# Decoder layer with self-attention, context attention and expert-routed feed-forward

A Trainium2 kernel in raw Bass, and a series of changes to it. Each change is traced through the code, then its result is given.

The kernel runs two blocks in sequence. The first walks the batch in groups of four streams: SP loads `xt` and the context, PE multiplies operands split into a high and a low part, and ACT, GpSimd and VectorE share the softmax, normalisation and splitting work. Each group's result `x1` is stored to `x2_dram`. The second block reads `x2_dram` in groups of 512 tokens, alternates between the two buffers of `x2t` and `cw_wide`, routes the tokens over eight experts plus a shared one, and stores the sum to `out`. Explicit semaphores, whose counts grow with the group index, order all engines and DMAs.

## The inputs

The reference program's inputs, by name, type and shape:

~~~text
x: float32 [32, 112, 256]
ctx_1024: float32 [32, 375, 256]
L0_attn_norm_w: float32 [256]
L0_attn_norm_b: float32 [256]
L0_attn_qkv_w: float32 [768, 256]
L0_attn_qkv_b: float32 [768]
L0_attn_proj_w: float32 [256, 256]
L0_attn_proj_b: float32 [256]
L0_xattn_w_cq: float32 [256]
L0_xattn_b_cq: float32 []
L0_xattn_w_c: float32 [256]
L0_xattn_b_c: float32 []
L0_xattn_w_q: float32 [256]
L0_xattn_b_q: float32 []
L0_xattn_W_l: float32 [256, 1024]
L0_xattn_b_l: float32 [256]
L0_ffn_gate_w: float32 [8, 256]
L0_ffn_correction_bias: float32 [8]
L0_ffn_Wg: float32 [8, 256, 128]
L0_ffn_Wu: float32 [8, 256, 128]
L0_ffn_Wd: float32 [8, 128, 256]
L0_ffn_Wg_s: float32 [256, 128]
L0_ffn_Wu_s: float32 [256, 128]
L0_ffn_Wd_s: float32 [128, 256]
~~~

## The kernel

This version passes the check below. Parts that the changes do not touch are left out, as marked.

~~~python
from contextlib import ExitStack
import numpy as np
import concourse.bass as bass
from concourse import mybir
F32 = mybir.dt.float32
F32R = mybir.dt.float32r
ALU = mybir.AluOpType
ACT = mybir.ActivationFunctionType
AX = mybir.AxisListType.X
P = 128
STREAMS = 4
LN_EPS = 1e-5
NEXP = 8
EXPERT_SCALE = 2.5
ROUTE_TINY = 1e-20
FFN_TOKENS = 512
FFN_TILES = FFN_TOKENS // P
def f32(ap):
    return ap.bitcast(F32)
def decoder_layer(nc, x, ctx, ctx_t, norm_w, norm_b, qkv_wt, qk_b, v_b, proj_wt, proj_b, w_cq, b_cq, w_c, b_c,
                  w_q, b_q, wl_t, b_l, gate_t, corr, wg, wu, wd, wg_s, wu_s, wd_s, ident_in, tri8_in,
                  tri4_in, diag_in, out):
    B, L, D = x.shape
    S = ctx.shape[1]
    KB = D // P
    I = wg.shape[2]
    G = STREAMS
    NGRP = B // G
    SB = 125
    NSB = S // SB
    SP_ = S + S % 2
    TOK = G * L
    ATT_SCALE = float(1.0 / np.sqrt(L))
    NT = B * L
    NG2 = NT // FFN_TOKENS
    NE = NEXP + 1
    assert D == 256 and I == P and NSB * SB == S and NG2 * FFN_TOKENS == NT and NG2 % 2 == 1
    x2_dram = nc.dram_tensor("x2_scratch", (NT, D), F32, kind="Internal").ap()
    cw_dram = nc.dram_tensor("cw_scratch", (2, NEXP, FFN_TOKENS), F32, kind="Internal").ap()
    def mm3(pe, dst, a_hi, a_lo, b_hi, b_lo, first, last, **kw):
        pe.matmul(dst, a_lo, b_hi, start=first, stop=False, **kw)
        pe.matmul(dst, a_hi, b_lo, start=False, stop=False, **kw)
        return pe.matmul(dst, a_hi, b_hi, start=False, stop=last, **kw)
    outer = ExitStack()
    with outer:
        bank = [outer.enter_context(nc.psum_tensor(f"bank{n}", [P, 512], F32)) for n in range(8)]
        ident = outer.enter_context(nc.sbuf_tensor("ident", [P, P], F32))
        held = outer.enter_context(nc.sbuf_tensor("held", [P, 1 + STREAMS], F32))
        x2_st = outer.enter_context(nc.semaphore("x2_stored"))
        with ExitStack() as c1:
            def sb(name, shape, dt=F32):
                return c1.enter_context(nc.sbuf_tensor(name, shape, dt))
            def sem(name):
                return c1.enter_context(nc.semaphore(name))
            v_bank = bank[4:6]
            m_bank = bank[6]
            ctxf = sb("ctxf", [P, G, NSB, D])
            tmp_all = sb("tmp", [P, G, 512])
            staging = ctxf[:, :, :, :].rearrange("p g b d -> p (g b d)")
# ... lines 60 to 126 left out
            t_a, a_hi_ok, a_lo_ok = sem("a_transposed"), sem("a_hi_ready"), sem("a_lo_ready")
            c2q_mm, c2q_ok, x3_ok = sem("c2q_product"), sem("c2q_copied"), sem("c_c2q_ready")
            t_x, x_hi_ok, x_lo_ok = sem("x23_transposed"), sem("x23_hi_ready"), sem("x23_lo_ready")
            t_m, mneg_ok, mexp_ok, minv_ok, mrow_ok = sem("m_transposed"), sem("m_max"), sem("m_exp"), sem("m_inv_sum"), sem("b_att_rows")
            t_b, b4_ok, bm_ok, q2c_mm, q2cr_ok = sem("b_att_transposed"), sem("b_att_columns"), sem("b_att_masked"), sem("q2c_product"), sem("q2c_rows")
            t_q, q2c_ok, x4_ok, x4_hi_ok, x4_lo_ok = sem("q2c_transposed"), sem("q2c_ready"), sem("x4_ready"), sem("x4_hi_ready"), sem("x4_lo_ready")
            z_mm, x2_ok = sem("z_product"), sem("x2_ready")
            smx_raw, smx2_raw, b_sum_ok = sem("scores_max_raw"), sem("sim_max_raw"), sem("b_sum_ready")
            NSETUP = 15
            x_tiles = x.rearrange("b t d -> t b d")
            x2_tiles = x2_dram.rearrange("(b t) d -> t b d", t=L)
            LN1_STEPS = 10
            block = c1.enter_context(nc.Block())
            @block.sync
            def _(sp):
                sp.dma_start(xt[:, :, :], x_tiles[:, 0:G, :]).then_inc(x_in, 16)
                sp.dma_start(ident[:, :], ident_in).then_inc(w_in, 16)
                sp.dma_start(nw[:, :], norm_w).then_inc(w_in, 16)
                sp.dma_start(nb[:, :], norm_b).then_inc(w_in, 16)
                sp.dma_start(wqkv_f[:, :, :], qkv_wt.rearrange("(k p) n -> p k n", p=P)).then_inc(w_in, 16)
                sp.dma_start(qk_bias0[:, :], qk_b.partition_broadcast(L)).then_inc(w_in, 16)
                sp.dma_start(v_bias0[:, :], v_b).then_inc(w_in, 16)
                sp.dma_start(wp_f[:, :, :], proj_wt.rearrange("(k p) n -> p k n", p=P)).then_inc(w_in, 16)
                sp.dma_start(wl_f[:, :, :], wl_t.rearrange("(k p) n -> p k n", p=P)).then_inc(w_in, 16)
                sp.dma_start(pb_wide[:, :], proj_b.partition_broadcast(L)).then_inc(w_in, 16)
                sp.dma_start(bl_wide[:, :], b_l.partition_broadcast(L)).then_inc(w_in, 16)
                sp.dma_start(wc_wide[:, :], w_c.partition_broadcast(L)).then_inc(w_in, 16)
                sp.dma_start(wcq[:, :], w_cq).then_inc(w_in, 16)
                sp.dma_start(wq[:, :], w_q).then_inc(w_in, 16)
                sp.dma_start(diag[:, :, :], diag_in.partition_broadcast(L)).then_inc(w_in, 16)
                for n, b in enumerate((b_cq, b_c, b_q)):
                    sp.dma_start(b3[:, n:n + 1], b.partition_broadcast(L)).then_inc(w_in, 16)
                def group(i, last):
                    batch = sp.snap(G * i)
                    for j in range(G):
                        if j == 0:
                            sp.wait_ge(cx_lo_ok, G * i)
                            sp.wait_ge(w_in, 16)
                        sp.dma_start(ctxtf[:, j, :, :], ctx_t[bass.ds(batch + j, 1)].rearrange("o (k p) s -> p (o k) s", p=P)).then_inc(cx_in[j], 16)
                        sp.dma_start(ctxf[0:SB, j, :, :], ctx[bass.ds(batch + j, 1)].rearrange("o (k p) d -> p (o k) d", p=SB)).then_inc(cx_in[j], 16)
                    if not last:
                        sp.wait_ge(hh_ok, G * (i + 1))
                        sp.wait_ge(res0_ok, G * (i + 1))
                        sp.wait_ge(w_in, 16)
                        sp.dma_start(xt[:, :, :], x_tiles[:, bass.ds(batch + G, G), :]).then_inc(x_in, 16)
                    sp.wait_ge(x2_ok, G * (i + 1))
                    sp.wait_ge(w_in, 16)
                    sp.dma_start(x2_tiles[:, bass.ds(batch, G), :], x1[:, :, :]).then_inc(x2_st, 16)
                sp.wait_ge(w_split, 2 * (KB + 2))
                sp.wait_ge(bias_mm, 1)
                with sp.Fori(0, NGRP - 1) as i:
                    group(i, False)
                group(NGRP - 1, True)
                sp.wait_ge(x2_st, 16 * NGRP)
            @block.tensor
            def _(pe):
                pe.wait_ge(wide, 1)
                for k in range(KB):
                    pe.matmul(m_bank[0:L, :], nb_wide[:, k, :], wqkv_f[:, k, 0:2 * D], start=(k == 0), stop=(k == KB - 1))
                for half in range(KB):
# ... lines 187 to 192 left out
                def group(i):
                    ev = [G * i + j + 1 for j in range(G)]
                    for j in range(G):
                        pe.wait_ge(hh_ok, ev[j])
                        pe.wait_ge(x2_ok, G * i)
                        for k in range(KB):
                            last = pe.transpose(bank[j][:, k * L:(k + 1) * L], hh[:, j, k * P:(k + 1) * P], ident[0:L, 0:L])
                        last.then_inc(t_h, 1)
                    for j in range(G):
                        pe.wait_ge(h_lo_ok, ev[j])
# ... lines 203 to 242 left out
                    for j in range(G):
                        pe.wait_ge(cw_lo_ok, ev[j])
                        pe.wait_ge(c_lo_ok, ev[j])
                        pe.wait_ge(cx_lo_ok, ev[j])
                        for k in range(KB):
                            last = mm3(pe, bank[j][0:L, 0:SP_], cw_hi[:, j, k, :], cw_lo[:, j, k, :], ctxt_hi[:, j, k, :],
# ... lines 249 to 257 left out
                    for j in range(G):
                        pe.wait_ge(a_lo_ok, ev[j])
                        for b in range(NSB):
                            t = slice(b * L, (b + 1) * L)
                            last = mm3(pe, bank[j][0:L, 0:D], op_hi[j][0:SB, t], op_lo[j][0:SB, t], ctx_hi[:, j, b, :],
                                       ctx_lo[:, j, b, :], b == 0, b == NSB - 1)
                        last.then_inc(c2q_mm, 1)
                    for j in range(2):
                        if j == 0:
# ... lines 267 to 307 left out
            def _(act):
                def residual(g):
                    act.wait_ge(x_in, 16 * (g + 1))
                    act.wait_ge(ln1_step, LN1_STEPS * (g + 1))
                    act.wait_ge(x1_ok, G * g)
                    for j in range(G):
                        act.activation(res[:, j, :], xt[:, j, :], ACT.Identity, bias=ln1[:, 9, j:j + 1],
                                       scale=ln1[:, 7, j:j + 1]).then_inc(res0_ok, 1)
                def context_hi(i, j):
                    act.wait_ge(cx_in[j], 32 * (i + 1))
                    act.wait_ge(c2q_mm, G * i)
                    act.activation(ctxt_hi[:, j, :, 0:S], ctxtf[:, j, :, :], ACT.Copy)
                    act.activation(ctx_hi[:, j, :, :], ctxf[0:SB, j, :, :], ACT.Copy).then_inc(cx_hi_ok, 1)
                def group(i, last):
                    ev = [G * i + j + 1 for j in range(G)]
                    for j in range(G):
                        act.wait_ge(t_h, ev[j])
                        act.activation(h_hi[:, :, j * L:(j + 1) * L], bank[j][:, 0:KB * L].rearrange("p (k t) -> p k t", k=KB),
                                       ACT.Copy).then_inc(h_hi_ok, 1)
                    context_hi(i, 0)
                    for j in range(G):
                        act.wait_ge(qk_f_ok, ev[j])
                        act.activation(op_hi[j][0:L, :], tmp[j][0:L, :], ACT.Copy).then_inc(qk_hi_ok, 1)
                    for half in range(KB):
                        act.wait_ge(v_mm, KB * i + half + 1)
                        act.activation(v_hi[:, half, :], v_bank[half][:, 0:TOK], ACT.Identity,
                                       bias=v_bias[:, half:half + 1]).then_inc(v_hi_ok, 1)
                    context_hi(i, 1)
                    for j in range(G):
                        act.wait_ge(smx_ok, ev[j])
                        for half in range(KB):
                            n = slice(half * D, (half + 1) * D)
                            e = act.activation(tmp[j][:, n], bank[j][:, n], ACT.Exp, bias=smx[:, j, half:half + 1], scale=ATT_SCALE,
                                               accum_out=ssum[:, j, half:half + 1])
                        e.then_inc(exp_ok, 1)
                    for j in range(G):
                        act.wait_ge(w_f_ok, ev[j])
                        act.activation(op_hi[j][:, :], tmp[j][:, :], ACT.Copy).then_inc(w_hi_ok, 1)
                    context_hi(i, 2)
                    for j in range(G):
                        act.wait_ge(g_mm, ev[j])
                        act.activation(op_hi[j][:, :], bank[j][:, :], ACT.Copy).then_inc(g_hi_ok, 1)
                    context_hi(i, 3)
                    for j in range(G):
                        act.wait_ge(t_c, ev[j])
                        tc = bank[j][:, 0:KB * L].rearrange("p (k t) -> p k t", k=KB)
                        act.activation(ct[:, j, :, :], tc, ACT.Copy).then_inc(ct_ok, 1)
                        act.activation(c_hi[:, j, :, :], tc, ACT.Copy).then_inc(c_hi_ok, 1)
                    for j in range(G):
                        act.wait_ge(ctw_ok, ev[j])
                        act.activation(cw_hi[:, j, :, :], ctw[:, j, :, :], ACT.Copy).then_inc(cw_hi_ok, 1)
                    for j in range(G):
                        act.wait_ge(smx2_ok, ev[j])
                        act.activation(tmp[j][0:L, 0:S], bank[j][0:L, 0:S], ACT.Exp, bias=smx2[:, j:j + 1],
                                       accum_out=ssum2[:, j:j + 1]).then_inc(exp2_ok, 1)
                    for j in range(G):
                        act.wait_ge(t_a, ev[j])
                        act.activation(op_hi[j][0:SB, 0:NSB * L], bank[j][0:SB, 0:NSB * L], ACT.Copy).then_inc(a_hi_ok, 1)
                    act.wait_ge(mneg_ok, i + 1)
                    act.activation(mexp[:, :], m_bank[0:G, 0:L], ACT.Exp, bias=mneg[:, :], accum_out=msum[:, :]).then_inc(mexp_ok, 1)
                    for j in range(G):
                        act.wait_ge(c2q_mm, ev[j])
                        act.activation(tmp[j][0:L, 0:D], bank[j][0:L, 0:D], ACT.Copy).then_inc(c2q_ok, 1)
                    for j in range(G):
                        act.wait_ge(t_x, ev[j])
                        act.activation(op_hi[j][:, 0:2 * KB * L], bank[j][:, 0:2 * KB * L], ACT.Copy).then_inc(x_hi_ok, 1)
                    act.wait_ge(x4_ok, i + 1)
                    act.activation(x4_hi[:, :, :, :], x4[:, :, :, :], ACT.Copy).then_inc(x4_hi_ok, 1)
                    if not last:
                        residual(i + 1)
                residual(0)
                act.wait_ge(bias_ok, 2)
                with act.Fori(0, NGRP - 1) as i:
                    group(i, False)
                group(NGRP - 1, True)
            @block.gpsimd
            def _(pool):
                def ln1_scalars(g):
                    pool.wait_ge(mv1_ok, G * (g + 1))
                    pool.wait_ge(res0_ok, G * g)
                    pool.wait_ge(hh_ok, G * g)
                    mean, var = mv1[:, :, 0], mv1[:, :, 1]
                    row = [ln1[:, n, :] for n in range(10)]
                    done = [0]
                    def step(ins):
                        done[0] += 1
                        ins.then_inc(ln1_step, 1)
                        if done[0] < LN1_STEPS:
                            pool.wait_ge(ln1_step, LN1_STEPS * g + done[0])
                    step(pool.tensor_tensor(row[0], var, eps[:, :], ALU.add))
                    step(pool.tensor_tensor(row[1], row[0], mhalf[:, :], ALU.pow))
                    step(pool.tensor_tensor(row[2], var, row[1], ALU.mult))
                    step(pool.tensor_tensor(row[3], row[2], row[1], ALU.mult))
                    step(pool.tensor_tensor(row[4], row[3], eps[:, :], ALU.add))
                    step(pool.tensor_tensor(row[5], row[4], mhalf[:, :], ALU.pow))
                    step(pool.tensor_tensor(row[6], row[5], row[1], ALU.mult))
                    step(pool.tensor_tensor(row[7], row[1], one[:, :], ALU.add))
                    step(pool.tensor_tensor(row[8], mean, row[1], ALU.mult))
                    step(pool.tensor_tensor(row[9], row[8], mone[:, :], ALU.mult))
                def residual_bias(g):
                    for j in range(G):
                        pool.wait_ge(res0_ok, G * g + j + 1)
                        pool.tensor_tensor(res[:, j, :], res[:, j, :], pb_wide[:, :], ALU.add).then_inc(res_ok, 1)
                def context_lo(i, j):
                    pool.wait_ge(cx_hi_ok, G * i + j + 1)
                    pool.tensor_tensor(ctxt_lo[:, j, :, 0:S], ctxtf[:, j, :, :], f32(ctxt_hi[:, j, :, 0:S]), ALU.subtract)
                    pool.tensor_tensor(ctx_lo[:, j, :, :], ctxf[0:SB, j, :, :], f32(ctx_hi[:, j, :, :]), ALU.subtract).then_inc(cx_lo_ok, 1)
                def group(i, last):
                    ev = [G * i + j + 1 for j in range(G)]
                    for j in range(G):
                        pool.wait_ge(qk_hi_ok, ev[j])
                        pool.tensor_tensor(op_lo[j][0:L, :], tmp[j][0:L, :], f32(op_hi[j][0:L, :]), ALU.subtract).then_inc(qk_lo_ok, 1)
                    context_lo(i, 0)
                    context_lo(i, 1)
                    context_lo(i, 2)
                    context_lo(i, 3)
                    if not last:
                        ln1_scalars(i + 1)
                    for j in range(G):
                        pool.wait_ge(mv2_ok, ev[j])
                        pool.tensor_tensor(r2a[:, j:j + 1], mv2[:, j, 1:2], eps[:, j:j + 1], ALU.add).then_inc(r2a_ok, 1)
                        pool.wait_ge(r2a_ok, ev[j])
                        pool.tensor_tensor(r2[:, j:j + 1], r2a[:, j:j + 1], mhalf[:, j:j + 1], ALU.pow).then_inc(r2_ok, 1)
                    for j in range(G):
                        pool.wait_ge(ct_ok, ev[j])
                        pool.tensor_tensor(pheld[:, j:j + 1], one[:, 0:1], one[:, 0:1], ALU.add)
                        for k in range(KB):
                            w = pool.tensor_scalar(ctw[:, j, k, :], ct[:, j, k, :], wcq[:, k:k + 1], wq[:, k:k + 1], ALU.mult, ALU.add)
                        w.then_inc(ctw_ok, 1)
                    for j in range(G):
                        pool.wait_ge(c_ok, ev[j])
                        pool.tensor_tensor(x1[:, j, :], x1[:, j, :], bl_wide[:, :], ALU.add).then_inc(x1b_ok, 1)
                    if not last:
                        residual_bias(i + 1)
                pool.wait_ge(w_in, 16 * (NSETUP + 2))
                pool.wait_ge(consts, 6)
                ln1_scalars(0)
                residual_bias(0)
                with pool.Fori(0, NGRP - 1) as i:
                    group(i, False)
                group(NGRP - 1, True)
            @block.vector
            def _(dve):
                def ln1_moments(g):
                    dve.wait_ge(x_in, 16 * (g + 1))
                    dve.wait_ge(ln1_step, LN1_STEPS * g)
                    for j in range(G):
                        dve.bn_stats(st1[:, j, :], xt[:, j, :]).then_inc(st1_ok, 1)
                    dve.wait_ge(st1_ok, G * (g + 1))
                    dve.tensor_copy(held[0:L, 0:1], mhalf[:, 0:1])
                    for j in range(G):
                        dve.bn_aggr(mv1[:, j, :], st1[:, j, :]).then_inc(mv1_ok, 1)
                def normalise_h(g):
                    dve.wait_ge(ln1_step, LN1_STEPS * (g + 1))
                    dve.wait_ge(t_h, G * g)
                    for j in range(G):
                        dve.tensor_scalar(hh[:, j, :], xt[:, j, :], mv1[:, j, 0:1], ln1[:, 6, j:j + 1], ALU.subtract,
                                          ALU.mult).then_inc(hh_ok, 1)
                def group(i, last):
                    ev = [G * i + j + 1 for j in range(G)]
                    for j in range(G):
# ... lines 469 to 472 left out
                    for j in range(G):
                        dve.wait_ge(qk_mm, ev[j])
                        dve.tensor_tensor(tmp[j][0:L, :], bank[j][0:L, :], qk_bias[:, :], ALU.add).then_inc(qk_f_ok, 1)
                    for half in range(KB):
                        dve.wait_ge(v_hi_ok, KB * i + half + 1)
                        dve.scalar_tensor_tensor(v_lo[:, half, :], v_bank[half][:, 0:TOK], v_bias[:, half:half + 1],
                                                 f32(v_hi[:, half, :]), ALU.add, ALU.subtract).then_inc(v_lo_ok, 1)
                    for j in range(G):
                        dve.wait_ge(sc_mm, ev[j])
                        dve.reduce_max(ssum[:, j, :], bank[j][:, :].rearrange("p (h k) -> p h k", h=KB), AX).then_inc(smx_raw, 1)
                        dve.wait_ge(smx_raw, ev[j])
                        dve.tensor_scalar(smx[:, j, :], ssum[:, j, :], -ATT_SCALE, None, ALU.mult).then_inc(smx_ok, 1)
                    for j in range(G):
                        dve.wait_ge(exp_ok, ev[j])
# ... lines 487 to 492 left out
                    for j in range(G):
                        dve.wait_ge(w_hi_ok, ev[j])
                        dve.tensor_tensor(op_lo[j][:, :], tmp[j][:, :], f32(op_hi[j][:, :]), ALU.subtract).then_inc(w_lo_ok, 1)
                    if not last:
                        ln1_moments(i + 1)
                    for j in range(G):
                        dve.wait_ge(g_hi_ok, ev[j])
                        dve.tensor_tensor(op_lo[j][:, :], bank[j][:, :], f32(op_hi[j][:, :]), ALU.subtract).then_inc(g_lo_ok, 1)
                    dve.wait_ge(res_ok, G * (i + 1))
                    dve.wait_ge(x2_st, 16 * i)
                    for j in range(G):
                        dve.wait_ge(ao_mm, ev[j])
                        dve.tensor_tensor(x1[:, j, :], bank[j][0:L, 0:D], res[:, j, :], ALU.add).then_inc(x1_ok, 1)
                        dve.wait_ge(x1_ok, ev[j])
                        dve.bn_stats(st2[:, j, :], x1[:, j, :]).then_inc(st2_ok, 1)
                        dve.wait_ge(st2_ok, ev[j])
                        dve.tensor_copy(held[0:L, 1 + j:2 + j], mhalf[:, 0:1])
                        dve.bn_aggr(mv2[:, j, :], st2[:, j, :]).then_inc(mv2_ok, 1)
                    for j in range(G):
                        dve.wait_ge(r2_ok, ev[j])
                        dve.wait_ge(mv2_ok, ev[j])
                        dve.tensor_scalar(c[:, j, :], x1[:, j, :], mv2[:, j, 0:1], r2[:, j:j + 1], ALU.subtract, ALU.mult).then_inc(c_ok, 1)
                    for j in range(G):
                        dve.wait_ge(c_hi_ok, ev[j])
                        dve.tensor_tensor(c_lo[:, j, :, :], bank[j][:, 0:KB * L].rearrange("p (k t) -> p k t", k=KB),
                                          f32(c_hi[:, j, :, :]), ALU.subtract).then_inc(c_lo_ok, 1)
                        dve.wait_ge(c_ok, ev[j])
                        if j:
                            dve.wait_ge(rdot_ok, ev[j - 1])
                        else:
                            dve.wait_ge(rdot_ok, G * i)
                        dve.scalar_tensor_tensor(cwc[:, :], c[:, j, :], 1.0, wc_wide[:, :], ALU.mult, ALU.mult,
                                                 accum_out=rdot[:, j:j + 1]).then_inc(rdot_ok, 1)
                    for j in range(G):
                        dve.wait_ge(cw_hi_ok, ev[j])
                        dve.tensor_tensor(cw_lo[:, j, :, :], ctw[:, j, :, :], f32(cw_hi[:, j, :, :]), ALU.subtract).then_inc(cw_lo_ok, 1)
                    for j in range(G):
# ... lines 530 to 532 left out
                        dve.scalar_tensor_tensor(m4[:, j:j + 1], ssum2[:, j:j + 1], b_sum[:, 0:1], rdot[:, j:j + 1], ALU.add,
                                                 ALU.add).then_inc(m4_ok, 1)
                        dve.tensor_scalar(smx2[:, j:j + 1], ssum2[:, j:j + 1], -1.0, None, ALU.mult).then_inc(smx2_ok, 1)
                    for j in range(G):
                        dve.wait_ge(exp2_ok, ev[j])
                        dve.reciprocal(sinv2[:, j:j + 1], ssum2[:, j:j + 1]).then_inc(sinv2_ok, 1)
                        dve.wait_ge(sinv2_ok, ev[j])
                        dve.tensor_scalar(tmp[j][0:L, 0:S], tmp[j][0:L, 0:S], sinv2[:, j:j + 1], None, ALU.mult).then_inc(a_f_ok, 1)
                    dve.wait_ge(t_m, i + 1)
                    dve.reduce_max(mneg[:, :], m_bank[0:G, 0:L], AX, negate=True).then_inc(mneg_ok, 1)
                    for j in range(G):
                        dve.wait_ge(a_hi_ok, ev[j])
# ... lines 545 to 548 left out
                    dve.wait_ge(minv_ok, i + 1)
                    dve.tensor_scalar(mrow[:, :], mexp[:, :], minv[:, 0:1], None, ALU.mult).then_inc(mrow_ok, 1)
                    for j in range(G):
                        dve.wait_ge(c2q_ok, ev[j])
# ... lines 553 to 576 left out
                    for j in range(G):
                        dve.wait_ge(z_mm, ev[j])
                        dve.wait_ge(x1b_ok, ev[j])
                        dve.tensor_tensor(x1[:, j, :], bank[j][0:L, 0:D], x1[:, j, :], ALU.add).then_inc(x2_ok, 1)
                dve.memset(mhalf[:, :], -0.5).then_inc(consts, 1)
                dve.memset(eps[:, :], LN_EPS).then_inc(consts, 1)
                dve.memset(one[:, :], 1.0).then_inc(consts, 1)
                dve.memset(mone[:, :], -1.0).then_inc(consts, 1)
                dve.memset(f32(ctxt_hi[:, :, :, S:SP_]), 0.0).then_inc(consts, 1)
                dve.memset(f32(ctxt_lo[:, :, :, S:SP_]), 0.0).then_inc(consts, 1)
                dve.wait_ge(consts, 6)
                ln1_moments(0)
                dve.wait_ge(w_in, 16 * (NSETUP + 2))
                dve.tensor_copy(nb_wide[:, :, :], nb[:, :].unsqueeze(2).to_broadcast([P, KB, L])).then_inc(wide, 1)
                normalise_h(0)
                for k in range(KB):
                    dve.tensor_scalar(wqkv_hi[:, k, :], wqkv_f[:, k, :], nw[:, k:k + 1], None, ALU.mult).then_inc(w_split, 1)
                dve.tensor_copy(wp_hi[:, :, :], wp_f[:, :, :]).then_inc(w_split, 1)
                dve.tensor_copy(wl_hi[:, :, :], wl_f[:, :, :]).then_inc(w_split, 1)
# ... lines 596 to 603 left out
                dve.wait_ge(bias_mm, 1)
                dve.tensor_tensor(qk_bias[:, :], m_bank[0:L, :], qk_bias0[:, :], ALU.add).then_inc(bias_ok, 1)
                dve.tensor_tensor(v_bias[:, :], v_bank[0][:, 0:KB], v_bias0[:, :], ALU.add).then_inc(bias_ok, 1)
                dve.wait_ge(bias_ok, 2)
                with dve.Fori(0, NGRP - 1) as i:
                    group(i, False)
                group(NGRP - 1, True)
        with ExitStack() as c2:
            def sb(name, shape, dt=F32):
                return c2.enter_context(nc.sbuf_tensor(name, shape, dt))
            def sem(name):
                return c2.enter_context(nc.semaphore(name))
            T = FFN_TILES
            g_bank, u_bank, y_bank, h_bank = bank[0:2], bank[2:4], bank[4:6], bank[6:8]
            ORDER = [NEXP] + list(range(NEXP))
# ... lines 619 to 653 left out
            t_cw, cwt_ok, cw_st, cw_in = sem("cw_transposed"), sem("cw_copied"), sem("cw_stored"), sem("cw_in")
            gu_mm, sg_ok, sgw_ok, af_ok, a_hi_ok, a_lo_ok = sem("gate_up_product"), sem("silu_ready"), sem("silu_weighted"), sem("act_ready"), sem("act_hi"), sem("act_lo")
            y_mm, out_ok = sem("down_product"), sem("out_ready")
            x2_g = x2_dram.rearrange("(t p) d -> p t d", p=P)
            out_g = out.rearrange("b l d -> (b l) d").rearrange("(t p) d -> p t d", p=P)
            ROUTE_STEPS = 23
            block = c2.enter_context(nc.Block())
            @block.sync
            def _(sp):
                def load_x2(g, p):
                    if not (isinstance(g, int) and g < 2):
                        sp.wait_ge(out_st, 16 * (g - 1))
                        sp.wait_ge(x2_in, 16)
                    sp.dma_start(x2t[p][:, :, :], x2_g[:, bass.ds(T * g, T), :]).then_inc(x2_in, 16)
                def spread_cw(g, p):
                    sp.wait_ge(cwt_ok, g + 1)
                    sp.dma_start(cw_dram[p], cwt[:, :]).then_inc(cw_st, 16)
                    sp.wait_ge(cw_st, 16 * (g + 1))
                    sp.dma_start(cw_wide[p][:, :, :], cw_dram[p].partition_broadcast(P)).then_inc(cw_in, 16)
                def store(g, p):
                    sp.wait_ge(out_ok, 2 * (g + 1))
                    sp.wait_ge(x2_in, 16)
                    sp.dma_start(out_g[:, bass.ds(T * g, T), :], x2t[p][:, :, :]).then_inc(out_st, 16)
                load_x2(0, 0)
                sp.dma_start(corr_w[:, :], corr.partition_broadcast(P)).then_inc(wk_in, 16)
                sp.dma_start(tri8[:, :, :], tri8_in.partition_broadcast(P)).then_inc(wk_in, 16)
                sp.dma_start(tri4[:, :, :], tri4_in.partition_broadcast(P)).then_inc(wk_in, 16)
                sp.dma_start(gate_f[:, :, :], gate_t.rearrange("(k p) n -> p k n", p=P)).then_inc(wk_in, 16)
                for e in ORDER:
                    for half, (w, ws) in enumerate(((wg, wg_s), (wu, wu_s))):
                        src = ws if e == NEXP else w[e]
                        sp.dma_start(wgu_f[:, e, half, :, :], src.rearrange("(k p) n -> p k n", p=P)).then_inc(wx_in[e], 16)
                    sp.dma_start(wd_f[:, e, :], wd_s if e == NEXP else wd[e]).then_inc(wx_in[e], 16)
                spread_cw(0, 0)
                with sp.Fori(0, NG2 // 2) as it:
                    for p in range(2):
                        load_x2(2 * it + p + 1, 1 - p)
                        spread_cw(2 * it + p + 1, 1 - p)
                        store(2 * it + p, p)
                store(NG2 - 1, 0)
                sp.wait_ge(out_st, 16 * NG2)
            @block.tensor
            def _(pe):
                def turn_h3(g):
                    pe.wait_ge(h3_ok, T * (g + 1))
# ... lines 699 to 708 left out
                def turn_logits(g):
                    for t in range(T):
                        last = pe.transpose(h_bank[1][:, t * 2 * NEXP:(t + 1) * 2 * NEXP], lgt[:, t * P:(t + 1) * P],
                                            ident[0:2 * NEXP, 0:2 * NEXP])
                    last.then_inc(t_lg, 1)
                def turn_cw(g):
                    pe.wait_ge(route, ROUTE_STEPS * (g + 1))
                    for t in range(T):
                        last = pe.transpose(h_bank[0][0:NEXP, t * P:(t + 1) * P], cw[:, t, :], ident[:, :])
                    last.then_inc(t_cw, 1)
# ... lines 719 to 740 left out
                def group(g, p, last):
                    gate_up(g, p, 0)
                    for n in range(1, NE):
                        if n == 3 and not last:
                            pe.wait_ge(lgt_ok, g + 2)
                        gate_up(g, p, n)
                        down(g, p, n - 1)
                        if not last:
                            if n == 1:
                                turn_h3(g + 1)
                            if n == 2:
                                logits(g + 1, 1 - p)
                            if n == 3:
                                turn_logits(g + 1)
                            if n == 5:
                                turn_cw(g + 1)
                    down(g, p, NE - 1)
# ... lines 758 to 770 left out
            def _(act):
                def h3_high(g, p):
                    for k in range(KB):
                        act.wait_ge(t_h3, KB * g + k + 1)
                        act.activation(h3_hi[p][:, k, :], h_bank[k][:, :], ACT.Copy).then_inc(h3_hi_ok, 1)
                def copy_logits(g):
                    act.wait_ge(lg_mm, g + 1)
                    act.activation(lgt[:, :], h_bank[0][0:2 * NEXP, :], ACT.Copy).then_inc(lgt_ok, 1)
                def exp_logits(g):
                    act.wait_ge(lg_ok, g + 1)
                    act.activation(den[:, :, :], lg[:, :, :], ACT.Exp, scale=-1.0).then_inc(eneg_ok, 1)
                def copy_cw(g):
                    act.wait_ge(t_cw, g + 1)
                    act.wait_ge(cw_st, 16 * g)
                    act.activation(cwt[:, :], h_bank[0][0:NEXP, :], ACT.Copy).then_inc(cwt_ok, 1)
                def expert(g, p, n):
                    b = (p + n) % 2
                    act.wait_ge(gu_mm, 2 * (NE * g + n) + 1)
                    act.activation(sg[b][:, :], g_bank[b][:, :], ACT.Silu).then_inc(sg_ok, 1)
                def act_high(g, p, n):
                    b = (p + n) % 2
                    act.wait_ge(af_ok, NE * g + n + 1)
                    act.activation(a_hi[b][:, :], af[b][:, :], ACT.Copy).then_inc(a_hi_ok, 1)
                def group(g, p, last):
                    expert(g, p, 0)
                    for n in range(1, NE):
                        expert(g, p, n)
                        act_high(g, p, n - 1)
                        if not last:
                            if n == 1:
                                h3_high(g + 1, 1 - p)
                            if n == 2:
                                copy_logits(g + 1)
                            if n == 3:
                                exp_logits(g + 1)
                            if n == 5:
                                copy_cw(g + 1)
                    act_high(g, p, NE - 1)
                h3_high(0, 0)
                copy_logits(0)
                exp_logits(0)
                copy_cw(0)
                with act.Fori(0, NG2 // 2) as it:
                    group(2 * it, 0, False)
                    group(2 * it + 1, 1, False)
                group(NG2 - 1, 0, True)
            @block.gpsimd
            def _(pool):
                def rstd(g):
                    pool.wait_ge(mv3_ok, T * (g + 1))
                    pool.wait_ge(h3_ok, T * g)
                    pool.tensor_tensor(r3a[:, :], mv3[:, :, 1], eps2[:, :], ALU.add).then_inc(r3a_ok, 1)
                    pool.wait_ge(r3a_ok, g + 1)
                    pool.tensor_tensor(r3[:, :], r3a[:, :], mhalf2[:, :], ALU.pow).then_inc(r3_ok, 1)
                def expert(g, p, n):
                    b = (p + n) % 2
                    pool.wait_ge(sg_ok, NE * g + n + 1)
                    if n == 1:
                        pool.wait_ge(cw_in, 16 * (g + 1))
                    pool.tensor_tensor(sg[b][:, :], sg[b][:, :], cw_wide[p][:, ORDER[n], :], ALU.mult).then_inc(sgw_ok, 1)
                def group(g, p, last):
                    if not last:
                        rstd(g + 1)
                    for n in range(1, NE):
                        expert(g, p, n)
                pool.wait_ge(half_ok, 2)
                rstd(0)
                with pool.Fori(0, NG2 // 2) as it:
                    group(2 * it, 0, False)
                    group(2 * it + 1, 1, False)
                group(NG2 - 1, 0, True)
            @block.vector
            def _(dve):
                def moments(g, p):
                    dve.wait_ge(x2_in, 16 * (g + 1))
                    dve.wait_ge(r3_ok, g)
                    for t in range(T):
                        dve.bn_stats(st3[:, t, :], x2t[p][:, t, :]).then_inc(st3_ok, 1)
                    dve.wait_ge(st3_ok, T * (g + 1))
                    dve.tensor_copy(held[:, 0:1], mhalf2[:, 0:1])
                    for t in range(T):
                        dve.bn_aggr(mv3[:, t, :], st3[:, t, :]).then_inc(mv3_ok, 1)
                def normalise(g, p):
                    dve.wait_ge(r3_ok, g + 1)
                    dve.wait_ge(mv3_ok, T * (g + 1))
                    dve.wait_ge(t_h3, KB * g)
                    for t in range(T):
                        dve.tensor_scalar(h3[:, t, :], x2t[p][:, t, :], mv3[:, t, 0:1], r3[:, t:t + 1], ALU.subtract,
                                          ALU.mult).then_inc(h3_ok, 1)
                def h3_low(g, p):
                    for k in range(KB):
                        dve.wait_ge(h3_hi_ok, KB * g + k + 1)
                        dve.tensor_tensor(h3_lo[p][:, k, :], h_bank[k][:, :], f32(h3_hi[p][:, k, :]), ALU.subtract).then_inc(h3_lo_ok, 1)
                def sum_logits(g):
                    dve.wait_ge(t_lg, g + 1)
                    dve.tensor_copy(lg2[:, :, :], h_bank[1][:, 0:T * 2 * NEXP].rearrange("p (t n) -> p t n", t=T)).then_inc(lg2_ok, 1)
                    dve.wait_ge(lg2_ok, g + 1)
                    dve.tensor_tensor(lg[:, :, :], lg2[:, :, 0:NEXP], lg2[:, :, NEXP:2 * NEXP], ALU.add).then_inc(lg_ok, 1)
                def routing(g):
                    done = [0]
                    def step(ins):
                        done[0] += 1
                        ins.then_inc(route, 1)
                        dve.wait_ge(route, ROUTE_STEPS * g + done[0])
                    def pairs(a, n, axis):
                        return a.unsqueeze(axis).to_broadcast([P, T, n, n])
# ... lines 877 to 907 left out
                def product(g, p, n):
# ... lines 909 to 912 left out
                    else:
                        dve.wait_ge(sgw_ok, NEXP * g + n)
                    dve.tensor_tensor(af[b][:, :], u_bank[b][:, :], sg[b][:, :], ALU.mult).then_inc(af_ok, 1)
                def act_low(g, p, n):
                    b = (p + n) % 2
                    dve.wait_ge(a_hi_ok, NE * g + n + 1)
                    dve.tensor_tensor(a_lo[b][:, :], af[b][:, :], f32(a_hi[b][:, :]), ALU.subtract).then_inc(a_lo_ok, 1)
                def finish(g, p):
                    dve.wait_ge(y_mm, g + 1)
                    for q in range(2):
                        x2q = x2t[p][:, 2 * q:2 * q + 2, :]
                        dve.tensor_tensor(x2q, y_bank[q][:, :].rearrange("p (t d) -> p t d", t=2), x2q, ALU.add).then_inc(out_ok, 1)
                def group(g, p, last):
                    if not last:
                        moments(g + 1, 1 - p)
                    product(g, p, 0)
                    if not last:
                        normalise(g + 1, 1 - p)
                    for n in range(1, NE):
                        product(g, p, n)
                        act_low(g, p, n - 1)
                        if not last:
                            if n == 1:
                                h3_low(g + 1, 1 - p)
                            if n == 3:
                                sum_logits(g + 1)
                            if n == 4:
                                routing(g + 1)
                    act_low(g, p, NE - 1)
                    finish(g, p)
                def split_expert(e):
# ... lines 944 to 948 left out
                    dve.tensor_tensor(wd_lo[:, e, :], wd_f[:, e, :], f32(wd_hi[:, e, :]), ALU.subtract).then_inc(w_lo_ok, 1)
                dve.memset(mhalf2[:, :], -0.5).then_inc(half_ok, 1)
                dve.memset(eps2[:, :], LN_EPS).then_inc(half_ok, 1)
                dve.wait_ge(half_ok, 2)
                moments(0, 0)
                dve.wait_ge(wk_in, 64)
                dve.tensor_copy(gate[:, :, 0:NEXP], gate_f[:, :, :]).then_inc(gate_hi_ok, 1)
                dve.wait_ge(gate_hi_ok, 1)
                dve.tensor_tensor(gate[:, :, NEXP:2 * NEXP], gate_f[:, :, :], f32(gate[:, :, 0:NEXP]), ALU.subtract).then_inc(gate_ok, 1)
                normalise(0, 0)
                split_expert(ORDER[0])
# ... lines 960 to 969 left out
def kernel(**inputs):
# ... lines 971 to 973 left out
    D = a["x"].shape[2]
    att, xat, ffn = (lambda n, p=p: a[f"L0_{p}_{n}"] for p in ("attn", "xattn", "ffn"))
    def columns(v):
        return v.reshape(-1, P).T
# ... lines 978 to 991 left out
    aps = {k: nc.dram_tensor(f"in_{k}", v.shape, mybir.dt.from_np(v.dtype), kind="ExternalInput").ap() for k, v in arrays.items()}
    out = nc.dram_tensor("out_dram", a["x"].shape, F32, kind="ExternalOutput").ap()
# ... lines 994 to 997 left out
~~~

## The check

Each version is built for the chip and then run in the instruction-level simulator with its race detector on. The run must end, and the outputs must be finite and agree with the reference within bounds. A version can fail by a data race (a PSUM bank conflict among them), a semaphore race, a deadlock, NaN or inf, wrong values, a read of memory that it has not written, or a refusal by the build. The simulator fills memory that was never written with NaN and refuses most reads of bytes that still belong to an earlier tile.

## Change 1, to the kernel above

~~~diff
--- before.py
+++ after.py
@@ -45,7 +45,7 @@
     with outer:
         bank = [outer.enter_context(nc.psum_tensor(f"bank{n}", [P, 512], F32)) for n in range(8)]
         ident = outer.enter_context(nc.sbuf_tensor("ident", [P, P], F32))
-        held = outer.enter_context(nc.sbuf_tensor("held", [P, 1 + STREAMS], F32))
+        held = outer.enter_context(nc.sbuf_tensor("held", [P, 1], F32))
         x2_st = outer.enter_context(nc.semaphore("x2_stored"))
         with ExitStack() as c1:
             def sb(name, shape, dt=F32):
@@ -430,7 +430,7 @@
                         pool.tensor_tensor(r2[:, j:j + 1], r2a[:, j:j + 1], mhalf[:, j:j + 1], ALU.pow).then_inc(r2_ok, 1)
                     for j in range(G):
                         pool.wait_ge(ct_ok, ev[j])
-                        pool.tensor_tensor(pheld[:, j:j + 1], one[:, 0:1], one[:, 0:1], ALU.add)
+                        pool.tensor_tensor(pheld[:, 0:1], one[:, 0:1], one[:, 0:1], ALU.add)
                         for k in range(KB):
                             w = pool.tensor_scalar(ctw[:, j, k, :], ct[:, j, k, :], wcq[:, k:k + 1], wq[:, k:k + 1], ALU.mult, ALU.add)
                         w.then_inc(ctw_ok, 1)
@@ -454,7 +454,7 @@
                     for j in range(G):
                         dve.bn_stats(st1[:, j, :], xt[:, j, :]).then_inc(st1_ok, 1)
                     dve.wait_ge(st1_ok, G * (g + 1))
-                    dve.tensor_copy(held[0:L, 0:1], mhalf[:, 0:1])
+                    dve.tensor_copy(held[0:L, :], mhalf[:, 0:1])
                     for j in range(G):
                         dve.bn_aggr(mv1[:, j, :], st1[:, j, :]).then_inc(mv1_ok, 1)
                 def normalise_h(g):
@@ -506,7 +506,7 @@
                         dve.wait_ge(x1_ok, ev[j])
                         dve.bn_stats(st2[:, j, :], x1[:, j, :]).then_inc(st2_ok, 1)
                         dve.wait_ge(st2_ok, ev[j])
-                        dve.tensor_copy(held[0:L, 1 + j:2 + j], mhalf[:, 0:1])
+                        dve.tensor_copy(held[0:L, :], mhalf[:, 0:1])
                         dve.bn_aggr(mv2[:, j, :], st2[:, j, :]).then_inc(mv2_ok, 1)
                     for j in range(G):
                         dve.wait_ge(r2_ok, ev[j])
@@ -847,7 +847,7 @@
                     for t in range(T):
                         dve.bn_stats(st3[:, t, :], x2t[p][:, t, :]).then_inc(st3_ok, 1)
                     dve.wait_ge(st3_ok, T * (g + 1))
-                    dve.tensor_copy(held[:, 0:1], mhalf2[:, 0:1])
+                    dve.tensor_copy(held[:, :], mhalf2[:, 0:1])
                     for t in range(T):
                         dve.bn_aggr(mv3[:, t, :], st3[:, t, :]).then_inc(mv3_ok, 1)
                 def normalise(g, p):
~~~

The change narrows held to a single column that every vector-engine filler copy writes, and makes the GpSimd filler add in each of the four streams write column 0 of pheld. Two things are to be checked: whether the successive tensor_copy writes to held are ordered against each other, and whether the successive writes to pheld[:, 0:1] are ordered against each other on all Q7 cores.

In the stream loop, `dve.tensor_copy(held[0:L, :], mhalf[:, 0:1])` stands behind `dve.wait_ge(st2_ok, ev[j])`. The `bn_stats` that raises `st2_ok` for stream j is queued after the copy of stream j - 1, and VectorE works its queue in order. The copies in `ln1_moments` and `moments` stand behind `st1_ok` and `st3_ok`, raised by `bn_stats` queued after the preceding copy. The writes to `held` are ordered.

The four GpSimd adds of a group all write `pheld[:, 0:1]` and carry no increment. Between the adds of streams 0 and 1 stand two `pool.tensor_scalar` instructions and `pool.wait_ge(ct_ok, ev[j])`. ACT raises `ct_ok` for all four streams before its first `act.wait_ge(ctw_ok, ev[j])` of the group, so that count says nothing about stream 0's add.

The Trainium skill (GPSIMD Engine Reference) says consecutive Pool instructions are no barrier between cores. The check asks here for a wait that covers the first add or an explicit drain, and neither stands there: the second write to `pheld` counts as a race with the first. On a chip both store the same `one` plus `one`, so only the check's rule is broken.

Verdict: it fails with a data race.

Result: the version failed with a data race.

~~~text
RaceCondition: Single-core race (core 0)
WRITE(pheld) without proper synchronization with prior op WRITE(pheld) which is Pool instruction #50, but this WRITE is only synchronized with Pool instructions through #48.
Prior Instruction I-1414 :  PL TensorTensor wait:S[ct_ready]>=R[Pool_tmp_1319] out=[dt.float32@pheld_set:[[4, 112], [1, 1]]] in=[dt.float32@one_set:[[4, 112], [1, 1]], dt.float32@one_set:[[4, 112], [1, 1]]] op=AluOpType.add 
Current Instruction I-1418 :  PL TensorTensor wait:S[ct_ready]>=R[Pool_tmp_1323] out=[dt.float32@pheld_set:[[4, 112], [1, 1]]] in=[dt.float32@one_set:[[4, 112], [1, 1]], dt.float32@one_set:[[4, 112], [1, 1]]] op=AluOpType.add 
~~~

## Change 2, to the kernel above

~~~diff
--- before.py
+++ after.py
@@ -45,7 +45,7 @@
     with outer:
         bank = [outer.enter_context(nc.psum_tensor(f"bank{n}", [P, 512], F32)) for n in range(8)]
         ident = outer.enter_context(nc.sbuf_tensor("ident", [P, P], F32))
-        held = outer.enter_context(nc.sbuf_tensor("held", [P, 1 + STREAMS], F32))
+        held = outer.enter_context(nc.sbuf_tensor("held", [P, 1], F32))
         x2_st = outer.enter_context(nc.semaphore("x2_stored"))
         with ExitStack() as c1:
             def sb(name, shape, dt=F32):
@@ -454,7 +454,7 @@
                     for j in range(G):
                         dve.bn_stats(st1[:, j, :], xt[:, j, :]).then_inc(st1_ok, 1)
                     dve.wait_ge(st1_ok, G * (g + 1))
-                    dve.tensor_copy(held[0:L, 0:1], mhalf[:, 0:1])
+                    dve.tensor_copy(held[0:L, :], mhalf[:, 0:1])
                     for j in range(G):
                         dve.bn_aggr(mv1[:, j, :], st1[:, j, :]).then_inc(mv1_ok, 1)
                 def normalise_h(g):
@@ -506,7 +506,7 @@
                         dve.wait_ge(x1_ok, ev[j])
                         dve.bn_stats(st2[:, j, :], x1[:, j, :]).then_inc(st2_ok, 1)
                         dve.wait_ge(st2_ok, ev[j])
-                        dve.tensor_copy(held[0:L, 1 + j:2 + j], mhalf[:, 0:1])
+                        dve.tensor_copy(held[0:L, :], mhalf[:, 0:1])
                         dve.bn_aggr(mv2[:, j, :], st2[:, j, :]).then_inc(mv2_ok, 1)
                     for j in range(G):
                         dve.wait_ge(r2_ok, ev[j])
@@ -669,6 +669,9 @@
                     sp.wait_ge(cwt_ok, g + 1)
                     sp.dma_start(cw_dram[p], cwt[:, :]).then_inc(cw_st, 16)
                     sp.wait_ge(cw_st, 16 * (g + 1))
+                    if not (isinstance(g, int) and g == 0):
+                        sp.wait_ge(x2_in, 16)
+                        sp.wait_ge(sgw_ok, NEXP * (g - 1))
                     sp.dma_start(cw_wide[p][:, :, :], cw_dram[p].partition_broadcast(P)).then_inc(cw_in, 16)
                 def store(g, p):
                     sp.wait_ge(out_ok, 2 * (g + 1))
@@ -847,7 +850,7 @@
                     for t in range(T):
                         dve.bn_stats(st3[:, t, :], x2t[p][:, t, :]).then_inc(st3_ok, 1)
                     dve.wait_ge(st3_ok, T * (g + 1))
-                    dve.tensor_copy(held[:, 0:1], mhalf2[:, 0:1])
+                    dve.tensor_copy(held[:, :], mhalf2[:, 0:1])
                     for t in range(T):
                         dve.bn_aggr(mv3[:, t, :], st3[:, t, :]).then_inc(mv3_ok, 1)
                 def normalise(g, p):
~~~

The change narrows held to one column and makes spread_cw wait on x2_in and sgw_ok before it reloads cw_wide[p] for any group but the first. Two things are to be checked: whether sgw_ok at NEXP * (g - 1) covers every earlier read of cw_wide[p] and is reachable, and whether the repeated vector-engine writes to held are ordered.

GpSimd reads `cw_wide[p]` in `expert` for n = 1 to 8 and raises `sgw_ok` once each, so eight times a group. Group g loads buffer g % 2, last read by group g - 2. When groups 0 to g - 2 are done, `sgw_ok` stands at 8 * (g - 1), which is the awaited value. For g = 1 the threshold is 0. For g of 2 or more, SP has already passed `sp.wait_ge(out_ok, 2 * (g + 1))` in the store of group g - 2. VectorE raises that in `finish`, behind products that wait for `sgw_ok`. The wait therefore covers the reads and cannot block. `x2_in` at 16 needs only the first load.

Each copy into `held` directly follows a wait on `st1_ok`, `st2_ok` or `st3_ok`. The `bn_stats` counted there is queued after the previous copy into `held`. The Trainium skill (PSUM — Partial Sum Buffer) states that VectorE's queue is strict FIFO, so completion of that `bn_stats` puts the earlier copy behind it. The writes are ordered.

Verdict: it passes the check.

Result: the version passed the check.

## Change 3, on top of change 2

~~~diff
--- before.py
+++ after.py
@@ -666,12 +666,12 @@
                         sp.wait_ge(x2_in, 16)
                     sp.dma_start(x2t[p][:, :, :], x2_g[:, bass.ds(T * g, T), :]).then_inc(x2_in, 16)
                 def spread_cw(g, p):
+                    used = None if isinstance(g, int) else sp.snap(NEXP * (g - 1))
                     sp.wait_ge(cwt_ok, g + 1)
                     sp.dma_start(cw_dram[p], cwt[:, :]).then_inc(cw_st, 16)
                     sp.wait_ge(cw_st, 16 * (g + 1))
-                    if not (isinstance(g, int) and g == 0):
-                        sp.wait_ge(x2_in, 16)
-                        sp.wait_ge(sgw_ok, NEXP * (g - 1))
+                    if used is not None:
+                        sp.wait_ge(sgw_ok, used)
                     sp.dma_start(cw_wide[p][:, :, :], cw_dram[p].partition_broadcast(P)).then_inc(cw_in, 16)
                 def store(g, p):
                     sp.wait_ge(out_ok, 2 * (g + 1))
~~~

The change computes the sgw_ok threshold with sp.snap at the top of spread_cw, waits on that value before the cw_wide load, and removes the x2_in wait there. Two things are to be checked: whether used still holds NEXP * (g - 1) of its own call at the sgw_ok wait, and whether the cw_wide[p] load builds and stays ordered without the x2_in wait.

The loop body calls `spread_cw` twice, with g = 2 * it + 1 and g = 2 * it + 2, and each call executes its own `sp.snap(NEXP * (g - 1))`. The two values are 16 * it and 16 * it + 8. Between the snap and `sp.wait_ge(sgw_ok, used)` nothing changes `it`, and the next trip executes both snaps again. The call `spread_cw(0, 0)` passes an int, so `used` is None and the first load, with no earlier reader, waits for no `sgw_ok`. Each wait holds its own threshold.

Both sides of the `cw_wide[p]` load have fixed addresses, since p is a Python 0 or 1. Only the threshold sits in a register, the form that `sp.wait_ge(cwt_ok, g + 1)` directly before the `cw_dram[p]` store already has. The removed wait counted loads into `x2t` and guarded no byte of `cw_wide`. `cw_st` at 16 * (g + 1) still orders the DRAM write before the load, and `sgw_ok` at 8 * (g - 1) covers the buffer's reads in group g - 2. The load stays ordered.

Verdict: it passes the check.

Result: the version passed the check.

## Change 4, to the kernel above

~~~diff
--- before.py
+++ after.py
@@ -661,9 +661,6 @@
             @block.sync
             def _(sp):
                 def load_x2(g, p):
-                    if not (isinstance(g, int) and g < 2):
-                        sp.wait_ge(out_st, 16 * (g - 1))
-                        sp.wait_ge(x2_in, 16)
                     sp.dma_start(x2t[p][:, :, :], x2_g[:, bass.ds(T * g, T), :]).then_inc(x2_in, 16)
                 def spread_cw(g, p):
                     sp.wait_ge(cwt_ok, g + 1)
@@ -675,6 +672,7 @@
                     sp.wait_ge(x2_in, 16)
                     sp.dma_start(out_g[:, bass.ds(T * g, T), :], x2t[p][:, :, :]).then_inc(out_st, 16)
                 load_x2(0, 0)
+                load_x2(1, 1)
                 sp.dma_start(corr_w[:, :], corr.partition_broadcast(P)).then_inc(wk_in, 16)
                 sp.dma_start(tri8[:, :, :], tri8_in.partition_broadcast(P)).then_inc(wk_in, 16)
                 sp.dma_start(tri4[:, :, :], tri4_in.partition_broadcast(P)).then_inc(wk_in, 16)
@@ -685,11 +683,18 @@
                         sp.dma_start(wgu_f[:, e, half, :, :], src.rearrange("(k p) n -> p k n", p=P)).then_inc(wx_in[e], 16)
                     sp.dma_start(wd_f[:, e, :], wd_s if e == NEXP else wd[e]).then_inc(wx_in[e], 16)
                 spread_cw(0, 0)
-                with sp.Fori(0, NG2 // 2) as it:
-                    for p in range(2):
-                        load_x2(2 * it + p + 1, 1 - p)
-                        spread_cw(2 * it + p + 1, 1 - p)
-                        store(2 * it + p, p)
+                def group(g, p, more):
+                    spread_cw(g + 1, 1 - p)
+                    store(g, p)
+                    if more:
+                        sp.wait_ge(out_st, 16 * (g + 1))
+                        sp.wait_ge(x2_in, 16)
+                        load_x2(g + 2, p)
+                with sp.Fori(0, NG2 // 2 - 1) as it:
+                    group(2 * it, 0, True)
+                    group(2 * it + 1, 1, True)
+                group(NG2 - 3, 0, True)
+                group(NG2 - 2, 1, False)
                 store(NG2 - 1, 0)
                 sp.wait_ge(out_st, 16 * NG2)
             @block.tensor
~~~

The change issues load_x2 for groups 0 and 1 up front, loads group g + 2 after store(g), and peels the last two groups from the loop. Two things are to be checked: whether x2_in reaching 16 * (g + 1) in moments proves that group g's own load has landed, and whether x2t[p] is fully stored before load_x2(g + 2, p) overwrites it.

`load_x2(0, 0)` and `load_x2(1, 1)` now stand next to each other with no wait between them. Both raise `x2_in` by 16, so 32 increments can be under way at once. In `moments(0, 0)` VectorE runs `dve.wait_ge(x2_in, 16 * (g + 1))`, which is 16, and then `bn_stats` on `x2t[0]`. The Trainium skill (DMA: Bandwidth & Descriptors) states that completion is not FIFO per issuing engine and that a later DMA's early completions can fill a shared count. The 16 can come from parts of both loads, with `x2t[0]` not fully landed. The wait proves nothing about group 0's own load: a semaphore race on `x2_in`.

`load_x2(g + 2, p)` follows `store(g, p)` and `sp.wait_ge(out_st, 16 * (g + 1))`. At that point only stores 0 to g have been issued, so the full count means store g has finished reading `x2t[p]`. The overwrite is ordered. The ambiguity lies with the first two loads.

Verdict: it fails with a semaphore race.

Result: the version failed with a semaphore race.

~~~text
SemaphoreRace: DVE (I-4020) waits for semaphore $201 x2_in >= 16, which can be met by SP (I-2101) (incremented it to 16) and also by SP (I-2102) (incremented it to 32): on hardware the wait may pass after either.
~~~
